# Moving the third and fourth layer-norm applications from the vector engine to the scalar engine

A Trainium2 kernel in raw Bass, reviewed for correctness before it was run.

## The reference

~~~python
import numpy as np
import jax
import jax.numpy as jnp
def _softmax(x, axis=-1):
    return jax.nn.softmax(x, axis=axis)
def _gelu(x):
    return jax.nn.gelu(x, approximate=True)
def _silu(x):
    return jax.nn.silu(x)
def _sigmoid(x):
    return jax.nn.sigmoid(x)
def _layernorm(x, axis=-1, eps=1e-05):
    m = jnp.mean(x, axis=axis, keepdims=True)
    v = jnp.var(x, axis=axis, keepdims=True)
    return (x - m) / jnp.sqrt(v + eps)
def _scatter_add(tgt, idx, src, axis=0):
    return tgt.at[idx].add(src)
def _segment_sum(src, seg, n):
    return jax.ops.segment_sum(src, seg, n)
kernel_name = 'mk_adj_resnorm_d4_adj_r2_8dc669'
def setup_inputs(seed: int=0):
    np.random.seed(seed)
    _w = jnp.asarray
    def _rec_inputs():
        import jax
        import jax.numpy as jnp
        _gk = jax.random.key(seed)
        x = -0.0003929 + 0.9999 * jax.random.normal(jax.random.fold_in(_gk, 1), (32, 256, 256), jnp.float32)
        _a = jax.random.bernoulli(jax.random.fold_in(_gk, 2), 0.0625, (32, 256, 256))
        _a = jnp.logical_or(_a, jnp.eye(256, dtype=bool))
        _af = _a.astype(jnp.float32)
        _af = _af * jax.random.uniform(jax.random.fold_in(_gk, 3), (32, 256, 256), jnp.float32, 0.05, 1)
        adj = _af
        _nm = jnp.ones((32, 256), dtype=bool)
        nodemask = _nm
        return (x, adj, nodemask)
    x, adj, nodemask = _rec_inputs()
    def _L0_gnn_setup():
        import jax, jax.numpy as jnp
        import numpy as np
        EPS = 1e-06
        key = jax.random.key(seed)
        k1, k2, k3 = jax.random.split(key, 3)
        B, N, F, O = (8, 2048, 256, 256)
        x = jax.random.normal(k1, (B, N, F), dtype=jnp.float32)
        adj = jax.random.uniform(k2, (B, N, N), dtype=jnp.float32)
        W = jax.random.normal(k3, (O, 2 * F), dtype=jnp.float32) * (1.0 / np.sqrt(2 * F))
        return {'x': x, 'adj': adj, 'W': W}
    _L0_gnn_all = _L0_gnn_setup()
    _L0_gnn_in = {k: v for k, v in _L0_gnn_all.items() if k in ('W',)}
    del _L0_gnn_all
    def _L1_gnn_setup():
        import jax, jax.numpy as jnp
        import numpy as np
        B, N, F_IN, F_HID, F_OUT = (32, 512, 256, 256, 256)
        def _gcn_layer(x, adj, W, b):
            support = jnp.einsum('bnf,fh->bnh', x, W)
            return jnp.einsum('bnm,bmh->bnh', adj, support) + b
        key = jax.random.key(seed)
        ks = jax.random.split(key, 8)
        def xavier(k, fan_in, fan_out):
            bound = float(np.sqrt(6.0 / (fan_in + fan_out)))
            return jax.random.uniform(k, (fan_in, fan_out), jnp.float32, -bound, bound)
        return {'batch_graph': jax.random.normal(ks[0], (B, N, F_IN), jnp.float32), 'adj': jax.random.uniform(ks[1], (B, N, N), jnp.float32), 'W1': xavier(ks[2], F_IN, F_HID), 'b1': jnp.zeros((F_HID,), jnp.float32), 'W2': xavier(ks[3], F_HID, F_HID), 'b2': jnp.zeros((F_HID,), jnp.float32), 'W3': xavier(ks[4], F_HID, F_OUT), 'b3': jnp.zeros((F_OUT,), jnp.float32)}
    _L1_gnn_all = _L1_gnn_setup()
    _L1_gnn_in = {k: v for k, v in _L1_gnn_all.items() if k in ('W1', 'b1', 'W2', 'b2', 'W3', 'b3')}
    del _L1_gnn_all
    def _L2_gnn_setup():
        import jax, jax.numpy as jnp
        import numpy as np
        HEADS = 8
        DIM_HEAD = 64
        LA = 0.33
        LD = 0.33
        LG = 0.33
        key = jax.random.key(seed)
        ks = jax.random.split(key, 6)
        B, N, D = (4, 512, 256)
        inner = HEADS * DIM_HEAD
        x = jax.random.normal(ks[0], (B, N, D), jnp.float32)
        mask = jax.random.uniform(ks[1], (B, N)) < 0.9
        adjacency_mat = (jax.random.uniform(ks[2], (B, N, N)) < 0.05).astype(jnp.float32)
        distance_mat = jax.random.uniform(ks[3], (B, N, N), jnp.float32) * 5.0
        W_qkv = jax.random.normal(ks[4], (D, inner * 3), jnp.float32) * 0.02
        W_out = jax.random.normal(ks[5], (inner, D), jnp.float32) * 0.02
        b_out = jnp.zeros((D,), jnp.float32)
        return {'x': x, 'mask': mask, 'adjacency_mat': adjacency_mat, 'distance_mat': distance_mat, 'W_qkv': W_qkv, 'W_out': W_out, 'b_out': b_out}
    _L2_gnn_all = _L2_gnn_setup()
    _L2_gnn_in = {k: v for k, v in _L2_gnn_all.items() if k in ('W_qkv', 'W_out', 'b_out')}
    del _L2_gnn_all
    def _L3_gnn_setup():
        import jax, jax.numpy as jnp
        import numpy as np
        IN_DIM = 256
        ATT_DIM = 64
        B, N = (4, 2048)
        key = jax.random.key(seed)
        k1, k2, k3, k4 = jax.random.split(key, 4)
        x = jax.random.normal(k1, (B, N, IN_DIM), dtype=jnp.float32)
        adj_matrix = (jax.random.uniform(k2, (B, N, N)) < 0.05).astype(jnp.float32)
        W_qk = jax.random.normal(k3, (2 * ATT_DIM, IN_DIM), dtype=jnp.float32) / np.sqrt(IN_DIM)
        W_v = jax.random.normal(k4, (IN_DIM, IN_DIM), dtype=jnp.float32) / np.sqrt(IN_DIM)
        return {'x': x, 'adj_matrix': adj_matrix, 'W_qk': W_qk, 'W_v': W_v}
    _L3_gnn_all = _L3_gnn_setup()
    _L3_gnn_in = {k: v for k, v in _L3_gnn_all.items() if k in ('W_qk', 'W_v')}
    del _L3_gnn_all
    return {'x': x, 'adj': adj, 'nodemask': nodemask, 'L0_gnn_W': _L0_gnn_in['W'], 'L1_gnn_W1': _L1_gnn_in['W1'], 'L1_gnn_b1': _L1_gnn_in['b1'], 'L1_gnn_W2': _L1_gnn_in['W2'], 'L1_gnn_b2': _L1_gnn_in['b2'], 'L1_gnn_W3': _L1_gnn_in['W3'], 'L1_gnn_b3': _L1_gnn_in['b3'], 'L2_gnn_W_qkv': _L2_gnn_in['W_qkv'], 'L2_gnn_W_out': _L2_gnn_in['W_out'], 'L2_gnn_b_out': _L2_gnn_in['b_out'], 'L3_gnn_W_qk': _L3_gnn_in['W_qk'], 'L3_gnn_W_v': _L3_gnn_in['W_v']}
def reference(x, adj, nodemask, L0_gnn_W, L1_gnn_W1, L1_gnn_b1, L1_gnn_W2, L1_gnn_b2, L1_gnn_W3, L1_gnn_b3, L2_gnn_W_qkv, L2_gnn_W_out, L2_gnn_b_out, L3_gnn_W_qk, L3_gnn_W_v):
    import jax
    import jax.numpy as jnp
    def _L0_gnn_ref(x, adj, W):
        import jax, jax.numpy as jnp
        import numpy as np
        EPS = 1e-06
        deg = jnp.sum(adj, axis=-1, keepdims=True)
        agg = jnp.einsum('bij,bjf->bif', adj, x) / jnp.maximum(deg, EPS)
        cat = jnp.concatenate([x, agg], axis=2)
        out = jnp.einsum('bnf,of->bno', cat, W)
        return jax.nn.relu(out)
    def _L1_gnn_ref(batch_graph, adj, W1, b1, W2, b2, W3, b3):
        import jax, jax.numpy as jnp
        import numpy as np
        B, N, F_IN, F_HID, F_OUT = (32, 512, 256, 256, 256)
        def _gcn_layer(x, adj, W, b):
            support = jnp.einsum('bnf,fh->bnh', x, W)
            return jnp.einsum('bnm,bmh->bnh', adj, support) + b
        x = jax.nn.relu(_gcn_layer(batch_graph, adj, W1, b1))
        x = jax.nn.relu(_gcn_layer(x, adj, W2, b2))
        out = _gcn_layer(x, adj, W3, b3)
        return out
    def _L2_gnn_ref(x, mask, adjacency_mat, distance_mat, W_qkv, W_out, b_out):
        import jax, jax.numpy as jnp
        import numpy as np
        HEADS = 8
        DIM_HEAD = 64
        LA = 0.33
        LD = 0.33
        LG = 0.33
        B, N, _ = x.shape
        scale = DIM_HEAD ** (-0.5)
        qkv = (x @ W_qkv).reshape(B, N, HEADS, 3, DIM_HEAD)
        q, k, v = (jnp.transpose(qkv[..., i, :], (0, 2, 1, 3)) for i in range(3))
        dots = jnp.einsum('bhid,bhjd->bhij', q, k) * scale
        big = jnp.finfo(dots.dtype).max
        m2 = mask[:, None, :, None] & mask[:, None, None, :]
        dots = jnp.where(m2, dots, -big)
        attn = jax.nn.softmax(dots, axis=-1) * LA
        adj = jnp.where(m2, adjacency_mat[:, None], 0.0)
        dist = jnp.where(m2, distance_mat[:, None], big)
        attn = attn + LG * adj + LD * jnp.exp(-dist)
        out = jnp.einsum('bhij,bhjd->bhid', attn, v)
        out = jnp.transpose(out, (0, 2, 1, 3)).reshape(B, N, HEADS * DIM_HEAD)
        return out @ W_out + b_out
    def _L3_gnn_ref(x, adj_matrix, W_qk, W_v):
        import jax, jax.numpy as jnp
        import numpy as np
        IN_DIM = 256
        ATT_DIM = 64
        B, N = (4, 2048)
        qk = jnp.einsum('bnd,ed->bne', x, W_qk)
        q, k = jnp.split(qk, 2, axis=-1)
        v = jnp.einsum('bnd,ed->bne', x, W_v)
        inv_scale = 1.0 / ATT_DIM ** 0.5
        scores = jnp.einsum('bnd,bmd->bnm', q, k) * inv_scale
        w = jnp.sum(scores * adj_matrix, axis=-1, keepdims=True)
        w = jax.nn.softmax(w, axis=1)
        return w * v
    x = _layernorm(x + _L0_gnn_ref(x, adj, L0_gnn_W), axis=-1)
    x = _layernorm(x + _L1_gnn_ref(x, adj, L1_gnn_W1, L1_gnn_b1, L1_gnn_W2, L1_gnn_b2, L1_gnn_W3, L1_gnn_b3), axis=-1)
    x = _layernorm(x + _L2_gnn_ref(x, nodemask, adj, adj, L2_gnn_W_qkv, L2_gnn_W_out, L2_gnn_b_out), axis=-1)
    x = _layernorm(x + _L3_gnn_ref(x, adj, L3_gnn_W_qk, L3_gnn_W_v), axis=-1)
    return x
_drawn_inputs = setup_inputs
def setup_inputs(seed=0):
    import zlib
    import numpy as np
    out = dict(_drawn_inputs(seed))
    spreads = {'L1_gnn_b1': (0.0, 0.1),
     'L1_gnn_b2': (0.0, 0.8),
     'L1_gnn_b3': (0.0, 2.0),
     'L2_gnn_b_out': (0.0, 0.8)}
    factors = {'L3_gnn_W_qk': 8.0, 'L3_gnn_W_v': 8.0}
    for name, (base, spread) in spreads.items():
        noise = np.random.default_rng([zlib.crc32(name.encode()), seed]).standard_normal(out[name].shape)
        drawn = base * np.exp(spread * noise) if base else spread * noise
        out[name] = jnp.asarray(drawn.astype(out[name].dtype))
    for name, factor in factors.items():
        out[name] = (out[name] * factor).astype(out[name].dtype)
    return out
~~~

## The kernel before

This version passed the check below.

Parts that the change does not touch are left out, as marked.

~~~python
from contextlib import ExitStack
import numpy as np
import concourse.bass as bass
from concourse import mybir
F32 = mybir.dt.float32
F32R = mybir.dt.float32r
ALU = mybir.AluOpType
ACT = mybir.ActivationFunctionType
AX = mybir.AxisListType
def graph_blocks_kernel(nc, x_d, adj_d, nodemask, xT_d, adjT_d, w0_d, w123_d, L1_b1, L1_b2, L1_b3, wqkv_d, wout_d,
                        L2_bout, w3_d, out):
    G, N, F = out.shape
    P = 128
    NT = N // P
    FT = F // P
    D = 64
    HEADS = wout_d.shape[0] * wout_d.shape[1] // D
    PAIRS = HEADS // 2
    INNER = HEADS * D
    LN_EPS, DEG_EPS = 1e-5, 1e-6
    MIX = 0.33
    ADJS = 4
    QK_SCALE = D ** -0.5
    BIG = 2.0 ** 100
    L3C = 2 * D + F
    HALF = 16
# ... lines 27 to 29 left out
    with ctx:
        def sb(name, shape, dt=F32):
            return ctx.enter_context(nc.sbuf_tensor(name, shape, dt))
        def sem(name):
            return ctx.enter_context(nc.semaphore(name))
        def sems(name, n=2):
            return [sem(f"{name}_{i}") for i in range(n)]
        w123_raw = sb("w123_raw", [P, 3, FT, F])
# ... lines 38 to 105 left out
        gate_col = sb("gate_col", [P, NT])
        x4_pre = sb("x4_pre", [P, NT, F])
        y_sb = sb("y_sb", [P, 2, NT, F])
        wout_raw = y_sb.rearrange("p b t f -> p (b t) f")
        early_sup, early_hidT = ([o[:, 2 * i:2 * i + 2] for o in oT] for i in range(2))
        def fT_of(g):
            return x3T if g == 1 else fT
        def sup_of(g):
            return early_sup if g == 1 else sup
        def hid_of(g):
            return x3_pre if g == 1 else hid
        def hidT_of(g):
            return early_hidT if g == 1 else hidT
        bn = sb("bn", [P, 4, NT, 6])
        mv = sb("mv", [P, 4, NT, 2])
        rstd = sb("rstd", [P, 4, NT])
        psum = ctx.enter_context(nc.psum_tensor("psum", [P, 8, 512], F32))
        SUP0 = 0
        SELF = 2
        AGG = 3
        GCN = 5
        X2T = 3
        VALUES = 6
        Y = 4
        X3T = 4
        PROJ3 = 0
        ADJK = 4
        GATE_ROW = 5
        GATE_COL = 5
        SUP = (5, 4, 1)
        HID = (1, 5)
        QK = (3, 6, 1, 0)
        SCORES = (2, 6, 4, 0)
        PROBT = ((6, 1), (7, 6), (2, 3), (5, 0))
        PV = (6, 7, 1, 0)
        MASK = 0
# ... lines 142 to 145 left out
        def halves(ap):
            return ap.rearrange("p (a b) -> p a b", a=2)
        dma_w0, dma_w123 = sems("dma_w0"), sems("dma_w123", 3)
        (dma_mask, dma_w3, dma_wqkv, dma_wout, dma_biases) = (
            sem(n) for n in ("dma_mask", "dma_w3", "dma_wqkv", "dma_wout", "dma_biases"))
        dma_x, dma_adj, dma_mask_row, dma_out = (sems(n) for n in ("dma_x", "dma_adj", "dma_mask_row", "dma_out"))
        dma_xT, dma_adjT = sems("dma_xT"), sems("dma_adjT")
        pool_const, pool_ident = sem("pool_const"), sem("pool_ident")
        pool_var, pool_rstd = sems("pool_var", 4), sems("pool_rstd", 4)
        (pe_mask, pe_w0, pe_w3, pe_xT, pe_adjT, pe_sup0, pe_self, pe_agg, pe_gcn, pe_x2T, pe_v,
         pe_qk, pe_scores, pe_probT, pe_pv, pe_y, pe_x3T, pe_proj3, pe_adjk, pe_gate_row, pe_gate_col) = (
            sem(n) for n in ("pe_mask", "pe_w0", "pe_w3", "pe_xT", "pe_adjT", "pe_sup0", "pe_self", "pe_agg",
                             "pe_gcn", "pe_x2T", "pe_v", "pe_qk", "pe_scores", "pe_probT", "pe_pv",
                             "pe_y", "pe_x3T", "pe_proj3", "pe_adjk", "pe_gate_row", "pe_gate_col"))
        pe_sup, pe_hid = sems("pe_sup", 3), sems("pe_hid")
        (act_w, act_mask, act_mask_fp, act_xT, act_adjT, act_deg, act_exp_adj, act_minus_big, act_sup0, act_self,
         act_x1_hi, act_x2T, act_v, act_qk, act_exp, act_probT, act_oT, act_x3T, act_qkv3, act_gate_exp,
         act_gate_col) = (
            sem(n) for n in ("act_w", "act_mask", "act_mask_fp", "act_xT", "act_adjT", "act_deg", "act_exp_adj",
                             "act_minus_big", "act_sup0", "act_self", "act_x1_hi", "act_x2T", "act_v", "act_qk",
                             "act_exp", "act_probT", "act_oT", "act_x3T", "act_qkv3", "act_gate_exp",
                             "act_gate_col"))
        act_sup, act_hid, act_hid_hi = sems("act_sup", 3), sems("act_hid"), sems("act_hid_hi")
        (dve_w, dve_xT, dve_adjT, dve_deg, dve_rdeg, dve_adj_sum, dve_extra, dve_sup0, dve_agg, dve_x1_pre,
         dve_x1_b3, dve_x1_lo, dve_x2_pre, dve_x2_bout, dve_x2T, dve_qk, dve_scores, dve_rsum, dve_prob, dve_oT,
         dve_x3_pre, dve_x3T, dve_k3_hi, dve_k3, dve_gate,
         dve_gate_shift, dve_gate_rsum, dve_gate_prob, dve_x4_pre, dve_y) = (
            sem(n) for n in ("dve_w", "dve_xT", "dve_adjT", "dve_deg", "dve_rdeg", "dve_adj_sum", "dve_extra",
                             "dve_sup0", "dve_agg", "dve_x1_pre", "dve_x1_b3", "dve_x1_lo", "dve_x2_pre",
                             "dve_x2_bout", "dve_x2T", "dve_qk", "dve_scores", "dve_rsum", "dve_prob", "dve_oT",
                             "dve_x3_pre", "dve_x3T", "dve_k3_hi", "dve_k3", "dve_gate", "dve_gate_shift",
                             "dve_gate_rsum", "dve_gate_prob", "dve_x4_pre", "dve_y"))
        dve_sup, dve_hid, dve_x = sems("dve_sup", 3), sems("dve_hid"), sems("dve_x", 3)
        dve_bn, dve_mv = sems("dve_bn", 4), sems("dve_mv", 4)
        def once(g):
            return min(g + 1, G)
        def nth(g, p):
            return min(PAIRS * g + p + 1, PAIRS * G)
        def nth2(g, p, i):
# ... lines 185 to 193 left out
        BIAS_DMAS = 4
        FIRST, LAST = 5, G + 1
        block = ctx.enter_context(nc.Block())
        @block.sync
        def _(sp):
            def fetch(dst, src, g, semaphore):
                sp.dma_start(dst[:, g % 2], src[bass.ds(g, 1)].rearrange("g p n f -> (g p) n f")) \
                    .then_inc(semaphore[g % 2], 16)
            def load_x(g):
# ... lines 203 to 207 left out
            def load_nodes(g):
                fetch(x_sb, x_d, g, dma_x)
                sp.dma_start(mask_row[:, g % 2], nodemask[bass.ds(g, 1)].broadcast_to([P, N])) \
                    .then_inc(dma_mask_row[g % 2], 16)
            def load_rest(g):
# ... lines 213 to 215 left out
            def load(g):
                reuse(sp, dve_x1_pre, once(g - 2))
                reuse(sp, dve_adjT, once(g - 2))
                reuse(sp, dve_xT, once(g - 2))
                reuse(sp, dve_adj_sum, once(g - 2))
                reuse(sp, act_deg, once(g - 2))
                reuse(sp, dve_extra, once(g - 2))
                reuse(sp, act_minus_big, once(g - 2))
                load_x(g)
                load_rest(g)
            def store(g):
                b = g % 2
                sp.wait_ge(dve_y, once(g))
                sp.dma_start(out_d[bass.ds(g, 1)].rearrange("g p n f -> (g p) n f"), y_sb[:, b]) \
                    .then_inc(dma_out[b], 16)
            sp.dma_start(mask_all_u8[:, :], nodemask).then_inc(dma_mask, 16)
            load_x(0)
            def load_w0(half):
                sp.dma_start(w0_raw[:, :, (1 - half) * F:(2 - half) * F], w0_d[half]).then_inc(dma_w0[half], 16)
            def load_w123(i):
                sp.dma_start(w123_raw[:, i], w123_d[i]).then_inc(dma_w123[i], 16)
            load_w0(0)
            load_w0(1)
# ... lines 239 to 245 left out
            load_w123(2)
            sp.dma_start(b1_col[:, :], L1_b1.rearrange("(k p) -> p k", p=P), allow_slow_non_contiguous=True) \
                .then_inc(dma_biases, 16)
            sp.dma_start(b2_col[:, :], L1_b2.rearrange("(k p) -> p k", p=P), allow_slow_non_contiguous=True) \
                .then_inc(dma_biases, 16)
            sp.dma_start(b3_row[:, :], L1_b3.rearrange("(a f) -> a f", a=1).broadcast_to([P, F])) \
                .then_inc(dma_biases, 16)
            sp.dma_start(bout_row[:, :], L2_bout.rearrange("(a f) -> a f", a=1).broadcast_to([P, F])) \
                .then_inc(dma_biases, 16)
            load_adj(1)
            load_nodes(1)
            sp.dma_start(wqkv_raw[:, :, :], wqkv_d).then_inc(dma_wqkv, 16)
            sp.dma_start(wout_raw[:, :, :], wout_d).then_inc(dma_wout, 16)
            sp.dma_start(w3_raw[:, :, :], w3_d).then_inc(dma_w3, 16)
            for k in range(2, G + 6):
                if live(k):
# ... lines 262 to 264 left out
            for b in range(2):
                sp.wait_ge(dma_out[b], 16 * (G // 2))
        @block.gpsimd
        def _(pool):
            nc.gpsimd.memset(one[:, :], 1.0)
            nc.gpsimd.memset(eps[:, :], LN_EPS)
            nc.gpsimd.memset(minus_half[:, :], -0.5).then_inc(pool_const, 1)
            nc.gpsimd.memset(ident[:, :], 0.0).then_inc(pool_ident, 1)
            pool.wait_ge(pool_ident, 1)
            nc.gpsimd.affine_select(out=ident[:, :], in_=ident[:, :], compare_op=ALU.not_equal, fill=1.0,
                                    base=0, pattern=[[-1, P]], channel_multiplier=1).then_inc(pool_ident, 1)
            pool.wait_ge(pool_const, 1)
            def norm_rstd(k, g):
                if not live(g):
                    return
                pool.wait_ge(dve_mv[k], once(g))
                nc.gpsimd.tensor_tensor(mv[:, k, :, 1], mv[:, k, :, 1], eps[:, :], ALU.add) \
                    .then_inc(pool_var[k], 1)
                pool.wait_ge(pool_var[k], once(g))
                nc.gpsimd.tensor_tensor(rstd[:, k], mv[:, k, :, 1], minus_half[:, :], ALU.pow) \
                    .then_inc(pool_rstd[k], 1)
            def slot(s):
                norm_rstd(3, s - 4)
                norm_rstd(1, s)
                norm_rstd(2, s - 2)
                norm_rstd(0, s + 1)
            def first_graphs():
                norm_rstd(0, 0)
# ... lines 293 to 316 left out
        def _(act):
            def copy(dst, src, scale=1.0):
                return nc.scalar.activation(dst, src, ACT.Copy, scale=scale)
            def weight_hi(dst, src):
                return copy(dst, src).then_inc(act_w, 1)
            def w0_hi(half):
                act.wait_ge(dma_w0[half], 16)
# ... lines 324 to 398 left out
            def x1_hi(g):
                if not live(g):
                    return
                act.wait_ge(dve_x[0], once(g))
                copy(fT_of(g)[0][:, :, :], x1[:, :, :]).then_inc(act_x1_hi, 1)
            def sup_hi(layer, g):
                if not live(g):
# ... lines 406 to 428 left out
            def values(g):
                if not live(g):
                    return
                act.wait_ge(pe_v, once(g))
                copy(v_sb[:, :, :], bank2(VALUES), scale=MIX).then_inc(act_v, 1)
            def qk_hi(g, p):
                if not live(g):
# ... lines 436 to 469 left out
            def gate_exps(g):
                if not live(g):
                    return
                act.wait_ge(dve_gate_shift, once(g))
                nc.scalar.activation(gate_exp[:, :], bank(GATE_ROW)[0:1, 0:N], ACT.Exp, bias=gate_shift[:, :],
                                     scale=-1.0, accum_out=gate_sum[:, :]).then_inc(act_gate_exp, 1)
            def gate_column(g):
                if not live(g):
                    return
                act.wait_ge(pe_gate_col, once(g))
                copy(gate_col[:, :], bank(GATE_COL)[:, 0:NT]).then_inc(act_gate_col, 1)
            def slot(s):
                probs_t(s - 3, 2, 0)
                probs_t(s - 3, 2, 1)
                hidden(0, s - 1)
                hidden_hi(0, s - 1)
                probs_t(s - 3, 3, 0)
                probs_t(s - 3, 3, 1)
# ... lines 488 to 497 left out
                hidden(1, s - 1)
                hidden_hi(1, s - 1)
                adj_exp(s)
                exps(s - 2, 1, 1)
                mask_bias(s - 1)
                adj_hi(s)
                sup_hi(2, s - 1)
                sup0_hi(s)
                values(s - 2)
                self_copy(s)
                qk_hi(s - 2, 3)
                gate_column(s - 4)
                probs_t(s - 2, 0, 0)
                probs_t(s - 2, 0, 1)
                probs_t(s - 2, 1, 0)
                probs_t(s - 2, 1, 1)
                x2_hi(s - 1)
                exps(s - 2, 2, 0)
                exps(s - 2, 2, 1)
                out_hi(s - 2, 0)
                x1_hi(s)
                x3_hi(s - 3)
                exps(s - 2, 3, 0)
                qk_hi(s - 1, 0)
# ... lines 522 to 526 left out
            def first_graphs():
# ... lines 528 to 624 left out
                probs_t(1, 0, 0)
                probs_t(1, 0, 1)
                probs_t(1, 1, 0)
                probs_t(1, 1, 1)
                exps(1, 2, 0)
                x2_hi(2)
                x3_hi(0)
                x1_hi(3)
                exps(1, 2, 1)
                exps(1, 3, 0)
                out_hi(1, 0)
                out_hi(1, 1)
                exps(1, 3, 1)
# ... lines 638 to 669 left out
                probs_t(2, 0, 1)
                x2_hi(3)
                probs_t(2, 1, 0)
                probs_t(2, 1, 1)
                exps(2, 2, 0)
                exps(2, 2, 1)
                x3_hi(1)
                x1_hi(4)
                out_hi(2, 0)
                out_hi(2, 1)
                exps(2, 3, 0)
                qk_hi(3, 0)
                exps(2, 3, 1)
# ... lines 683 to 685 left out
            def last_graphs():
                probs_t(G - 2, 2, 0)
                probs_t(G - 2, 2, 1)
                probs_t(G - 2, 3, 0)
                probs_t(G - 2, 3, 1)
                qk_hi(G - 1, 2)
                exps(G - 1, 0, 0)
                out_hi(G - 2, 2)
                exps(G - 1, 0, 1)
                out_hi(G - 2, 3)
                exps(G - 1, 1, 0)
                exps(G - 1, 1, 1)
                gate_exps(G - 3)
                qk_hi(G - 1, 3)
                probs_t(G - 1, 0, 0)
                gate_column(G - 3)
                probs_t(G - 1, 0, 1)
                probs_t(G - 1, 1, 0)
                probs_t(G - 1, 1, 1)
                exps(G - 1, 2, 0)
                exps(G - 1, 2, 1)
                x3_hi(G - 2)
                exps(G - 1, 3, 0)
                values(G - 1)
                exps(G - 1, 3, 1)
                tail_qkv(G - 2)
                out_hi(G - 1, 0)
                out_hi(G - 1, 1)
                probs_t(G - 1, 2, 0)
                probs_t(G - 1, 2, 1)
                probs_t(G - 1, 3, 0)
                probs_t(G - 1, 3, 1)
                out_hi(G - 1, 2)
                out_hi(G - 1, 3)
                gate_exps(G - 2)
                gate_column(G - 2)
                x3_hi(G - 1)
                tail_qkv(G - 1)
                gate_exps(G - 1)
                gate_column(G - 1)
            masks()
            first_graphs()
            for s in range(FIRST, LAST):
                slot(s)
            last_graphs()
        @block.vector
        def _(dve):
            V_ = nc.vector
            def f32(ap):
                return ap.bitcast(F32)
            def lo(dst, src, hi_part):
                return V_.tensor_tensor(dst, src, f32(hi_part), ALU.subtract)
            def weight_lo(dst, src, hi_part, number, last=True):
                dve.wait_ge(act_w, number)
                step = lo(dst, src, hi_part)
                if last:
                    step.then_inc(dve_w, 1)
# ... lines 743 to 754 left out
            def w3_lo():
                weight_lo(w3[1][:, :, :], w3_raw[:, :, :], w3[0][:, :, :], W_LAST)
            def norm_sums(k, src):
                for t in range(NT):
                    last = V_.bn_stats(out=bn[:, k, t], in_=src[:, t])
                last.then_inc(dve_bn[k], 1)
            def norm_stats(k, g):
# ... lines 762 to 769 left out
                if k == 3:
                    dve.wait_ge(dve_x4_pre, once(g))
                norm_sums(k, (x1_pre, x2_pre, x3_pre, x4_pre)[k])
            def norm_mean(k, g):
                if not live(g):
                    return
                dve.wait_ge(dve_bn[k], once(g))
                for t in range(NT):
                    last = V_.bn_aggr(out=mv[:, k, t], in_=bn[:, k, t])
                last.then_inc(dve_mv[k], 1)
            def norm_apply(k, g):
                if not live(g):
                    return
                dve.wait_ge(pool_rstd[k], once(g))
                if k == 2:
                    reuse(dve, dve_x4_pre, once(g - 1))
                src, dst = ((x1_pre, x1), (x2_pre, x2), (x3_pre, x3), (x4_pre, y_sb[:, g % 2]))[k]
                if k == 3:
                    reuse(dve, dma_out[g % 2], 16 * (g // 2))
                for t in range(NT):
                    last = V_.tensor_scalar(dst[:, t], src[:, t], mv[:, k, t, 0:1], rstd[:, k, t:t + 1],
                                            ALU.subtract, ALU.mult)
                last.then_inc(dve_y if k == 3 else dve_x[k], 1)
            def x_lo(g):
                if not live(g):
                    return
                dve.wait_ge(act_xT, once(g))
                lo(fT_of(g)[1][:, :, :], xT_sb[:, g % 2], fT_of(g)[0][:, :, :]).then_inc(dve_xT, 1)
            def adj_lo(g):
# ... lines 799 to 802 left out
            def degrees(g):
                if not live(g):
                    return
                dve.wait_ge(act_deg, once(g))
                V_.tensor_scalar(rdeg[:, :], deg[:, :], DEG_EPS, None, ALU.max).then_inc(dve_deg, 1)
                dve.wait_ge(dve_deg, once(g))
                V_.reciprocal(rdeg[:, :], rdeg[:, :]).then_inc(dve_rdeg, 1)
# ... lines 810 to 844 left out
            def relu_residual(g):
# ... lines 846 to 849 left out
                V_.scalar_tensor_tensor(out=x1_pre[:, :, :], in0=x1_pre[:, :, :], scalar=0.0, in1=x_sb[:, g % 2],
                                        op0=ALU.max, op1=ALU.add).then_inc(dve_x1_pre, 1)
            def bias_sum(dst, src, row):
                return V_.tensor_tensor(dst, src, row[:, :].unsqueeze(1).broadcast_to([P, NT, F]), ALU.add)
            def x1_bias(g):
                if not live(g):
                    return
                if g == 0:
                    dve.wait_ge(dma_biases, 16 * BIAS_DMAS)
                bias_sum(x1_b3[:, :, :], x1[:, :, :], b3_row).then_inc(dve_x1_b3, 1)
            def x2_bias(g):
                if not live(g):
                    return
                bias_sum(x2_bout[:, g % 2], x2[:, :, :], bout_row).then_inc(dve_x2_bout, 1)
            def x1_lo(g):
                if not live(g):
                    return
                dve.wait_ge(act_x1_hi, once(g))
                lo(fT_of(g)[1][:, :, :], x1[:, :, :], fT_of(g)[0][:, :, :]).then_inc(dve_x1_lo, 1)
            def sup_lo(layer, g):
                if not live(g):
                    return
                dve.wait_ge(act_sup[layer], once(g))
                lo(sup_of(g)[1][:, :, :], halves(bank(SUP[layer])), sup_of(g)[0][:, :, :]).then_inc(dve_sup[layer], 1)
            def hidden_lo(layer, g):
                if not live(g):
                    return
                dve.wait_ge(act_hid_hi[layer], once(g))
                lo(hidT_of(g)[1][:, :, :], hid_of(g)[:, :, :], hidT_of(g)[0][:, :, :]).then_inc(dve_hid[layer], 1)
            def gcn_out(g):
                if not live(g):
# ... lines 881 to 911 left out
            def probs(g, p, h):
# ... lines 913 to 916 left out
                for i in range(NT):
                    last = V_.scalar_tensor_tensor(out=prob[:, p % 2, i, h], in0=prob[:, p % 2, i, h],
                                                   scalar=rsum[:, p % 2, h, i:i + 1], in1=extra[:, g % 2, i],
                                                   op0=ALU.mult, op1=ALU.add)
                last.then_inc(dve_prob, 1)
            def out_lo(g, p):
                if not live(g):
                    return
                dve.wait_ge(act_oT, nth(g, p))
                lo(oT[1][:, p], bank(PV[p])[:, 0:N], oT[0][:, p]).then_inc(dve_oT, 1)
            def attention_out(g):
                if not live(g):
                    return
                dve.wait_ge(pe_y, once(g))
                dve.wait_ge(dve_x2_bout, once(g))
                V_.tensor_tensor(x3_pre[:, :, :], halves(bank(Y)), x2_bout[:, g % 2], ALU.add) \
                    .then_inc(dve_x3_pre, 1)
            def x3_lo(g):
                if not live(g):
                    return
                dve.wait_ge(act_x3T, once(g))
# ... lines 938 to 945 left out
            def tail_gate(g):
# ... lines 947 to 949 left out
                for t in range(NT):
                    last = V_.tensor_tensor_reduce(
                        out=gate_junk[:, t], in0=bank(ADJK)[:, t * P:(t + 1) * P].rearrange("p (a d) -> p a d", a=2),
                        in1=qkv3[:, t, 0:D].unsqueeze(1).broadcast_to([P, 2, D]), scale=-QK_SCALE, scalar=0.0,
                        op0=ALU.mult, op1=ALU.add, accum_out=minus_gate[:, t:t + 1])
                last.then_inc(dve_gate, 1)
            def gate_maximum(g):
                if not live(g):
                    return
                dve.wait_ge(pe_gate_row, once(g))
                V_.tensor_reduce(gate_shift[:, :], bank(GATE_ROW)[0:1, 0:N], AX.X, ALU.min).then_inc(dve_gate_shift, 1)
            def gate_probs(g):
                if not live(g):
                    return
                dve.wait_ge(act_gate_exp, once(g))
                V_.reciprocal(gate_rsum[:, :], gate_sum[:, :]).then_inc(dve_gate_rsum, 1)
                dve.wait_ge(dve_gate_rsum, once(g))
                V_.tensor_scalar(gate_prob[:, :], gate_exp[:, :], gate_rsum[:, :], None, ALU.mult) \
                    .then_inc(dve_gate_prob, 1)
            def tail_out(g):
                if not live(g):
                    return
                dve.wait_ge(act_gate_col, once(g))
                reuse(dve, dve_y, once(g - 1))
                for t in range(NT):
                    last = V_.scalar_tensor_tensor(out=x4_pre[:, t], in0=qkv3[:, t, 2 * D:L3C],
                                                   scalar=gate_col[:, t:t + 1], in1=x3[:, t],
                                                   op0=ALU.mult, op1=ALU.add)
                last.then_inc(dve_x4_pre, 1)
            def slot(s):
                scores(s - 4, 0, 0)
# ... lines 981 to 993 left out
                probs(s - 4, 0, 0)
                probs(s - 4, 0, 1)
                degrees(s - 2)
                hidden_lo(1, s - 3)
                adj_sum(s - 2)
                recip_sums(s - 4, 1)
                norm_apply(3, s - 7)
                probs(s - 4, 1, 0)
                attention_out(s - 5)
                adj_lo(s - 2)
                sup_lo(2, s - 3)
                norm_stats(2, s - 5)
                probs(s - 4, 1, 1)
# ... lines 1007 to 1012 left out
                relu_residual(s - 2)
                norm_apply(1, s - 3)
                qk_lo(s - 4, 3)
                tail_out(s - 6)
                norm_stats(0, s - 2)
                norm_mean(0, s - 2)
                norm_apply(2, s - 5)
                scores(s - 4, 2, 0)
                scores(s - 4, 2, 1)
                norm_apply(0, s - 2)
                x2_lo(s - 3)
                scores(s - 4, 3, 0)
                scores(s - 4, 3, 1)
# ... lines 1026 to 1044 left out
            def first_graphs():
# ... lines 1046 to 1124 left out
                scores(0, 2, 1)
                norm_apply(1, 1)
                scores(0, 3, 0)
                scores(0, 3, 1)
# ... lines 1129 to 1139 left out
                adj_sum(2)
                qk_lo(1, 1)
                out_lo(0, 1)
                adj_extra(2)
            def last_graphs():
                scores(G - 3, 0, 0)
                norm_apply(3, G - 6)
                hidden_lo(0, G - 2)
                out_lo(G - 4, 2)
                scores(G - 3, 0, 1)
                scores(G - 3, 1, 0)
                gate_maximum(G - 5)
                out_lo(G - 4, 3)
# ... lines 1153 to 1175 left out
                aggregate(G - 1)
                norm_apply(1, G - 2)
                relu_residual(G - 1)
                norm_stats(0, G - 1)
                tail_out(G - 5)
                qk_lo(G - 3, 3)
                norm_apply(2, G - 4)
                norm_mean(0, G - 1)
                scores(G - 3, 2, 0)
                scores(G - 3, 2, 1)
                norm_apply(0, G - 1)
                x2_lo(G - 2)
                scores(G - 3, 3, 0)
# ... lines 1189 to 1218 left out
                recip_sums(G - 2, 0)
                adj_extra(G - 1)
                out_lo(G - 3, 3)
                probs(G - 2, 0, 0)
                probs(G - 2, 0, 1)
                qk_lo(G - 2, 2)
                norm_apply(3, G - 5)
                hidden_lo(1, G - 1)
                recip_sums(G - 2, 1)
                attention_out(G - 3)
                norm_stats(2, G - 3)
                sup_lo(2, G - 1)
                probs(G - 2, 1, 0)
# ... lines 1232 to 1235 left out
                norm_mean(1, G - 1)
                qk_lo(G - 2, 3)
                tail_out(G - 4)
                norm_apply(1, G - 1)
                norm_stats(3, G - 4)
                scores(G - 2, 2, 0)
                norm_apply(2, G - 3)
                scores(G - 2, 2, 1)
                x2_lo(G - 1)
                scores(G - 2, 3, 0)
                norm_mean(3, G - 4)
                scores(G - 2, 3, 1)
                x3_lo(G - 3)
# ... lines 1249 to 1253 left out
                probs(G - 2, 3, 0)
                probs(G - 2, 3, 1)
                qk_lo(G - 1, 0)
                qk_lo(G - 1, 1)
                out_lo(G - 2, 1)
                tail_k(G - 3)
                norm_apply(3, G - 4)
                scores(G - 1, 0, 0)
                qk_lo(G - 1, 2)
                scores(G - 1, 0, 1)
                tail_gate(G - 3)
                scores(G - 1, 1, 0)
                out_lo(G - 2, 2)
# ... lines 1267 to 1277 left out
                qk_lo(G - 1, 3)
                norm_stats(2, G - 2)
                tail_out(G - 3)
                norm_mean(2, G - 2)
                scores(G - 1, 2, 0)
                scores(G - 1, 2, 1)
                norm_apply(2, G - 2)
                scores(G - 1, 3, 0)
                scores(G - 1, 3, 1)
                recip_sums(G - 1, 2)
                x3_lo(G - 2)
                norm_stats(3, G - 3)
                probs(G - 1, 2, 0)
# ... lines 1291 to 1297 left out
                out_lo(G - 1, 1)
                tail_gate(G - 2)
                out_lo(G - 1, 2)
                out_lo(G - 1, 3)
                gate_maximum(G - 2)
                x2_bias(G - 1)
                norm_apply(3, G - 3)
                gate_probs(G - 2)
                attention_out(G - 1)
                norm_stats(2, G - 1)
                norm_mean(2, G - 1)
                tail_out(G - 2)
                norm_apply(2, G - 1)
                x3_lo(G - 1)
                norm_stats(3, G - 2)
                norm_mean(3, G - 2)
                tail_k(G - 1)
                tail_gate(G - 1)
                gate_maximum(G - 1)
                gate_probs(G - 1)
                norm_apply(3, G - 2)
                tail_out(G - 1)
                norm_stats(3, G - 1)
                norm_mean(3, G - 1)
                norm_apply(3, G - 1)
            first_graphs()
            for s in range(FIRST, LAST):
                slot(s)
            last_graphs()
        @block.tensor
        def _(pe):
            mm = nc.tensor.matmul
            HI, LO = 0, 1
            ALL = ((0, 0), (0, 1), (1, 0))
            LEFT_LATE = (((0, 0), (0, 1)), ((1, 0),))
            RIGHT_LATE = (((0, 0), (1, 0)), ((0, 1),))
            def product(dst, terms, passes=ALL, opens=True, closes=True):
                steps = [(left[a], right[b]) for left, right in terms for a, b in passes]
                for n, (left, right) in enumerate(steps):
                    last = mm(dst, left, right, start=opens and n == 0, stop=closes and n == len(steps) - 1)
                return last
            def cut(parts, *index):
                return [a[index] for a in parts]
            A = slice(None)
            def block_of(i, size=P):
                return slice(i * size, (i + 1) * size)
            def transpose_tiles(dst, src):
                for r in range(2):
                    for t in range(2):
# ... lines 1347 to 1349 left out
            def keep_busy(free_bank, count):
                for _ in range(count):
                    nc.tensor.transpose(bank(free_bank)[:, 0:P], ident[:, :], ident[:, :])
            def nodes_product(dst, left, right, part, late=LEFT_LATE):
                for t in range(NT):
                    last = product(dst[:, t * F:(t + 1) * F],
# ... lines 1356 to 1413 left out
            def support(layer, g, part):
# ... lines 1415 to 1424 left out
                else:
                    if layer == 1:
                        pe.wait_ge(dve_hid[0], once(g))
                    if layer == 2:
                        pe.wait_ge(dve_hid[1], once(g))
                last = nodes_product(bank(SUP[layer]), hidT_of(g), [w[:, layer] for w in w123], part)
                if part == LO:
                    last.then_inc(pe_sup[layer], 1)
            def hidden(layer, g, part):
# ... lines 1434 to 1440 left out
                else:
                    pe.wait_ge(dve_sup[layer], once(g))
                if layer == 0:
                    last = nodes_product(bank(HID[0]), [w[:, 0] for w in w123], sup_of(g), part, RIGHT_LATE)
# ... lines 1445 to 1448 left out
            def gcn_out(g, part):
# ... lines 1450 to 1453 left out
                else:
                    pe.wait_ge(dve_sup[2], once(g))
                last = nodes_product(bank(GCN), [a[:, g % ADJS] for a in adjT], sup_of(g), part, RIGHT_LATE)
                if part == LO:
                    last.then_inc(pe_gcn, 1)
            def x2_transpose(g):
                if not live(g):
                    return
                pe.wait_ge(dve_x[1], once(g))
                transpose_tiles(bank(X2T), x2).then_inc(pe_x2T, 1)
            def values(g, part):
                if not live(g):
# ... lines 1466 to 1565 left out
            def project_out(g, part):
                if not live(g):
                    return
                if part == HI:
# ... lines 1570 to 1572 left out
                    pe.wait_ge(dve_oT, nth(g, 0))
                else:
                    pe.wait_ge(dve_oT, nth(g, 3))
                for t in range(NT):
# ... lines 1577 to 1579 left out
                if part == LO:
                    last.then_inc(pe_y, 1)
            def x3_transpose(g):
                if not live(g):
                    return
                pe.wait_ge(dve_scores, nth2(g + 1, 2, 1))
                pe.wait_ge(dve_x[2], once(g))
                transpose_tiles(bank(X3T), x3).then_inc(pe_x3T, 1)
            def tail_project(g, part):
                if not live(g):
                    return
                if part == HI:
                    weights(g, W_LAST)
                    pe.wait_ge(act_x3T, once(g))
                    pe.wait_ge(dve_scores, nth2(g + 1, 3, 1))
                else:
                    pe.wait_ge(dve_x3T, once(g))
                for t in range(NT):
# ... lines 1598 to 1623 left out
            def gate_column(g):
                if not live(g):
                    return
                pe.wait_ge(dve_gate_prob, once(g))
                pe.wait_ge(act_gate_exp, once(g))
                pe.wait_ge(dve_x2_pre, once(g + 3))
# ... lines 1630 to 1893 left out
_INS = ["x", "adj", "nodemask", "xT", "adjT", "w0", "w123", "L1_gnn_b1", "L1_gnn_b2", "L1_gnn_b3", "wqkv", "wout",
        "L2_gnn_b_out", "w3"]
def kernel(**inputs):
# ... lines 1897 to 1914 left out
    for name in _INS:
        a = _np.ascontiguousarray(inputs[name])
        arrays[f"in_{name}"] = a
        args.append(nc.dram_tensor(f"in_{name}", a.shape, _mybir.dt.from_np(a.dtype), kind="ExternalInput").ap())
    args.append(nc.dram_tensor("out_0", out_shape, F32, kind="ExternalOutput").ap())
# ... lines 1920 to 1923 left out
~~~

## The change

The vector engine carries most of the elementwise work, so the change takes the last two layer-norm applications off it. GpSimd extends its `rstd` step by computing `centre = -mean * rstd`. The scalar engine then forms `x * rstd + centre` with one `ACT.Identity` activation per node tile. New semaphores `pool_centre`, `act_x3` and `act_y` replace `dve_x[2]` and `dve_y`, and waits are added for `x3_pre` and `x3`.

~~~diff
--- before.py
+++ after.py
@@ -118,8 +118,10 @@
             return early_hidT if g == 1 else hidT
         bn = sb("bn", [P, 4, NT, 6])
         mv = sb("mv", [P, 4, NT, 2])
         rstd = sb("rstd", [P, 4, NT])
+        minus_mean = sb("minus_mean", [P, 2, NT])
+        centre = sb("centre", [P, 2, NT])
         psum = ctx.enter_context(nc.psum_tensor("psum", [P, 8, 512], F32))
         SUP0 = 0
         SELF = 2
         AGG = 3
@@ -151,8 +153,10 @@
         dma_x, dma_adj, dma_mask_row, dma_out = (sems(n) for n in ("dma_x", "dma_adj", "dma_mask_row", "dma_out"))
         dma_xT, dma_adjT = sems("dma_xT"), sems("dma_adjT")
         pool_const, pool_ident = sem("pool_const"), sem("pool_ident")
         pool_var, pool_rstd = sems("pool_var", 4), sems("pool_rstd", 4)
+        pool_minus, pool_centre = sems("pool_minus"), sems("pool_centre")
+        act_x3, act_y = sem("act_x3"), sem("act_y")
         (pe_mask, pe_w0, pe_w3, pe_xT, pe_adjT, pe_sup0, pe_self, pe_agg, pe_gcn, pe_x2T, pe_v,
          pe_qk, pe_scores, pe_probT, pe_pv, pe_y, pe_x3T, pe_proj3, pe_adjk, pe_gate_row, pe_gate_col) = (
             sem(n) for n in ("pe_mask", "pe_w0", "pe_w3", "pe_xT", "pe_adjT", "pe_sup0", "pe_self", "pe_agg",
                              "pe_gcn", "pe_x2T", "pe_v", "pe_qk", "pe_scores", "pe_probT", "pe_pv",
@@ -168,15 +172,15 @@
         act_sup, act_hid, act_hid_hi = sems("act_sup", 3), sems("act_hid"), sems("act_hid_hi")
         (dve_w, dve_xT, dve_adjT, dve_deg, dve_rdeg, dve_adj_sum, dve_extra, dve_sup0, dve_agg, dve_x1_pre,
          dve_x1_b3, dve_x1_lo, dve_x2_pre, dve_x2_bout, dve_x2T, dve_qk, dve_scores, dve_rsum, dve_prob, dve_oT,
          dve_x3_pre, dve_x3T, dve_k3_hi, dve_k3, dve_gate,
-         dve_gate_shift, dve_gate_rsum, dve_gate_prob, dve_x4_pre, dve_y) = (
+         dve_gate_shift, dve_gate_rsum, dve_gate_prob, dve_x4_pre) = (
             sem(n) for n in ("dve_w", "dve_xT", "dve_adjT", "dve_deg", "dve_rdeg", "dve_adj_sum", "dve_extra",
                              "dve_sup0", "dve_agg", "dve_x1_pre", "dve_x1_b3", "dve_x1_lo", "dve_x2_pre",
                              "dve_x2_bout", "dve_x2T", "dve_qk", "dve_scores", "dve_rsum", "dve_prob", "dve_oT",
                              "dve_x3_pre", "dve_x3T", "dve_k3_hi", "dve_k3", "dve_gate", "dve_gate_shift",
-                             "dve_gate_rsum", "dve_gate_prob", "dve_x4_pre", "dve_y"))
-        dve_sup, dve_hid, dve_x = sems("dve_sup", 3), sems("dve_hid"), sems("dve_x", 3)
+                             "dve_gate_rsum", "dve_gate_prob", "dve_x4_pre"))
+        dve_sup, dve_hid, dve_x = sems("dve_sup", 3), sems("dve_hid"), sems("dve_x")
         dve_bn, dve_mv = sems("dve_bn", 4), sems("dve_mv", 4)
         def once(g):
             return min(g + 1, G)
         def nth(g, p):
@@ -224,9 +228,9 @@
                 load_x(g)
                 load_rest(g)
             def store(g):
                 b = g % 2
-                sp.wait_ge(dve_y, once(g))
+                sp.wait_ge(act_y, once(g))
                 sp.dma_start(out_d[bass.ds(g, 1)].rearrange("g p n f -> (g p) n f"), y_sb[:, b]) \
                     .then_inc(dma_out[b], 16)
             sp.dma_start(mask_all_u8[:, :], nodemask).then_inc(dma_mask, 16)
             load_x(0)
@@ -282,8 +286,15 @@
                     .then_inc(pool_var[k], 1)
                 pool.wait_ge(pool_var[k], once(g))
                 nc.gpsimd.tensor_tensor(rstd[:, k], mv[:, k, :, 1], minus_half[:, :], ALU.pow) \
                     .then_inc(pool_rstd[k], 1)
+                if k >= 2:
+                    nc.gpsimd.tensor_scalar(minus_mean[:, k - 2], mv[:, k, :, 0], -1.0, None, ALU.mult) \
+                        .then_inc(pool_minus[k - 2], 1)
+                    pool.wait_ge(pool_minus[k - 2], once(g))
+                    pool.wait_ge(pool_rstd[k], once(g))
+                    nc.gpsimd.tensor_tensor(centre[:, k - 2], minus_mean[:, k - 2], rstd[:, k], ALU.mult) \
+                        .then_inc(pool_centre[k - 2], 1)
             def slot(s):
                 norm_rstd(3, s - 4)
                 norm_rstd(1, s)
                 norm_rstd(2, s - 2)
@@ -477,8 +488,21 @@
                 if not live(g):
                     return
                 act.wait_ge(pe_gate_col, once(g))
                 copy(gate_col[:, :], bank(GATE_COL)[:, 0:NT]).then_inc(act_gate_col, 1)
+            def norm_apply(k, g):
+                if not live(g):
+                    return
+                act.wait_ge(pool_centre[k - 2], once(g))
+                if k == 2:
+                    reuse(act, dve_x4_pre, once(g - 1))
+                if k == 3:
+                    reuse(act, dma_out[g % 2], 16 * (g // 2))
+                src, dst = ((x3_pre, x3), (x4_pre, y_sb[:, g % 2]))[k - 2]
+                for t in range(NT):
+                    last = nc.scalar.activation(dst[:, t], src[:, t], ACT.Identity,
+                                                bias=centre[:, k - 2, t:t + 1], scale=rstd[:, k, t:t + 1])
+                last.then_inc(act_y if k == 3 else act_x3, 1)
             def slot(s):
                 probs_t(s - 3, 2, 0)
                 probs_t(s - 3, 2, 1)
                 hidden(0, s - 1)
@@ -500,8 +524,9 @@
                 adj_exp(s)
                 exps(s - 2, 1, 1)
                 mask_bias(s - 1)
                 adj_hi(s)
+                norm_apply(3, s - 5)
                 sup_hi(2, s - 1)
                 sup0_hi(s)
                 values(s - 2)
                 self_copy(s)
@@ -511,8 +536,9 @@
                 probs_t(s - 2, 0, 1)
                 probs_t(s - 2, 1, 0)
                 probs_t(s - 2, 1, 1)
                 x2_hi(s - 1)
+                norm_apply(2, s - 3)
                 exps(s - 2, 2, 0)
                 exps(s - 2, 2, 1)
                 out_hi(s - 2, 0)
                 x1_hi(s)
@@ -627,8 +653,9 @@
                 probs_t(1, 1, 0)
                 probs_t(1, 1, 1)
                 exps(1, 2, 0)
                 x2_hi(2)
+                norm_apply(2, 0)
                 x3_hi(0)
                 x1_hi(3)
                 exps(1, 2, 1)
                 exps(1, 3, 0)
@@ -672,8 +699,9 @@
                 probs_t(2, 1, 0)
                 probs_t(2, 1, 1)
                 exps(2, 2, 0)
                 exps(2, 2, 1)
+                norm_apply(2, 1)
                 x3_hi(1)
                 x1_hi(4)
                 out_hi(2, 0)
                 out_hi(2, 1)
@@ -688,8 +716,9 @@
                 probs_t(G - 2, 2, 1)
                 probs_t(G - 2, 3, 0)
                 probs_t(G - 2, 3, 1)
                 qk_hi(G - 1, 2)
+                norm_apply(3, G - 4)
                 exps(G - 1, 0, 0)
                 out_hi(G - 2, 2)
                 exps(G - 1, 0, 1)
                 out_hi(G - 2, 3)
@@ -703,13 +732,15 @@
                 probs_t(G - 1, 1, 0)
                 probs_t(G - 1, 1, 1)
                 exps(G - 1, 2, 0)
                 exps(G - 1, 2, 1)
+                norm_apply(2, G - 2)
                 x3_hi(G - 2)
                 exps(G - 1, 3, 0)
                 values(G - 1)
                 exps(G - 1, 3, 1)
                 tail_qkv(G - 2)
+                norm_apply(3, G - 3)
                 out_hi(G - 1, 0)
                 out_hi(G - 1, 1)
                 probs_t(G - 1, 2, 0)
                 probs_t(G - 1, 2, 1)
@@ -718,12 +749,15 @@
                 out_hi(G - 1, 2)
                 out_hi(G - 1, 3)
                 gate_exps(G - 2)
                 gate_column(G - 2)
+                norm_apply(2, G - 1)
                 x3_hi(G - 1)
                 tail_qkv(G - 1)
+                norm_apply(3, G - 2)
                 gate_exps(G - 1)
                 gate_column(G - 1)
+                norm_apply(3, G - 1)
             masks()
             first_graphs()
             for s in range(FIRST, LAST):
                 slot(s)
@@ -780,17 +814,13 @@
             def norm_apply(k, g):
                 if not live(g):
                     return
                 dve.wait_ge(pool_rstd[k], once(g))
-                if k == 2:
-                    reuse(dve, dve_x4_pre, once(g - 1))
-                src, dst = ((x1_pre, x1), (x2_pre, x2), (x3_pre, x3), (x4_pre, y_sb[:, g % 2]))[k]
-                if k == 3:
-                    reuse(dve, dma_out[g % 2], 16 * (g // 2))
+                src, dst = ((x1_pre, x1), (x2_pre, x2))[k]
                 for t in range(NT):
                     last = V_.tensor_scalar(dst[:, t], src[:, t], mv[:, k, t, 0:1], rstd[:, k, t:t + 1],
                                             ALU.subtract, ALU.mult)
-                last.then_inc(dve_y if k == 3 else dve_x[k], 1)
+                last.then_inc(dve_x[k], 1)
             def x_lo(g):
                 if not live(g):
                     return
                 dve.wait_ge(act_xT, once(g))
@@ -927,8 +957,9 @@
             def attention_out(g):
                 if not live(g):
                     return
                 dve.wait_ge(pe_y, once(g))
+                reuse(dve, act_x3, once(g - 1))
                 dve.wait_ge(dve_x2_bout, once(g))
                 V_.tensor_tensor(x3_pre[:, :, :], halves(bank(Y)), x2_bout[:, g % 2], ALU.add) \
                     .then_inc(dve_x3_pre, 1)
             def x3_lo(g):
@@ -969,9 +1000,10 @@
             def tail_out(g):
                 if not live(g):
                     return
                 dve.wait_ge(act_gate_col, once(g))
-                reuse(dve, dve_y, once(g - 1))
+                reuse(dve, act_y, once(g - 1))
+                dve.wait_ge(act_x3, once(g))
                 for t in range(NT):
                     last = V_.scalar_tensor_tensor(out=x4_pre[:, t], in0=qkv3[:, t, 2 * D:L3C],
                                                    scalar=gate_col[:, t:t + 1], in1=x3[:, t],
                                                    op0=ALU.mult, op1=ALU.add)
@@ -996,9 +1028,8 @@
                 degrees(s - 2)
                 hidden_lo(1, s - 3)
                 adj_sum(s - 2)
                 recip_sums(s - 4, 1)
-                norm_apply(3, s - 7)
                 probs(s - 4, 1, 0)
                 attention_out(s - 5)
                 adj_lo(s - 2)
                 sup_lo(2, s - 3)
@@ -1015,9 +1046,8 @@
                 qk_lo(s - 4, 3)
                 tail_out(s - 6)
                 norm_stats(0, s - 2)
                 norm_mean(0, s - 2)
-                norm_apply(2, s - 5)
                 scores(s - 4, 2, 0)
                 scores(s - 4, 2, 1)
                 norm_apply(0, s - 2)
                 x2_lo(s - 3)
@@ -1142,9 +1172,8 @@
                 out_lo(0, 1)
                 adj_extra(2)
             def last_graphs():
                 scores(G - 3, 0, 0)
-                norm_apply(3, G - 6)
                 hidden_lo(0, G - 2)
                 out_lo(G - 4, 2)
                 scores(G - 3, 0, 1)
                 scores(G - 3, 1, 0)
@@ -1178,9 +1207,8 @@
                 relu_residual(G - 1)
                 norm_stats(0, G - 1)
                 tail_out(G - 5)
                 qk_lo(G - 3, 3)
-                norm_apply(2, G - 4)
                 norm_mean(0, G - 1)
                 scores(G - 3, 2, 0)
                 scores(G - 3, 2, 1)
                 norm_apply(0, G - 1)
@@ -1221,9 +1249,8 @@
                 out_lo(G - 3, 3)
                 probs(G - 2, 0, 0)
                 probs(G - 2, 0, 1)
                 qk_lo(G - 2, 2)
-                norm_apply(3, G - 5)
                 hidden_lo(1, G - 1)
                 recip_sums(G - 2, 1)
                 attention_out(G - 3)
                 norm_stats(2, G - 3)
@@ -1238,9 +1265,8 @@
                 tail_out(G - 4)
                 norm_apply(1, G - 1)
                 norm_stats(3, G - 4)
                 scores(G - 2, 2, 0)
-                norm_apply(2, G - 3)
                 scores(G - 2, 2, 1)
                 x2_lo(G - 1)
                 scores(G - 2, 3, 0)
                 norm_mean(3, G - 4)
@@ -1256,9 +1282,8 @@
                 qk_lo(G - 1, 0)
                 qk_lo(G - 1, 1)
                 out_lo(G - 2, 1)
                 tail_k(G - 3)
-                norm_apply(3, G - 4)
                 scores(G - 1, 0, 0)
                 qk_lo(G - 1, 2)
                 scores(G - 1, 0, 1)
                 tail_gate(G - 3)
@@ -1280,9 +1305,8 @@
                 tail_out(G - 3)
                 norm_mean(2, G - 2)
                 scores(G - 1, 2, 0)
                 scores(G - 1, 2, 1)
-                norm_apply(2, G - 2)
                 scores(G - 1, 3, 0)
                 scores(G - 1, 3, 1)
                 recip_sums(G - 1, 2)
                 x3_lo(G - 2)
@@ -1300,27 +1324,23 @@
                 out_lo(G - 1, 2)
                 out_lo(G - 1, 3)
                 gate_maximum(G - 2)
                 x2_bias(G - 1)
-                norm_apply(3, G - 3)
                 gate_probs(G - 2)
                 attention_out(G - 1)
                 norm_stats(2, G - 1)
                 norm_mean(2, G - 1)
                 tail_out(G - 2)
-                norm_apply(2, G - 1)
                 x3_lo(G - 1)
                 norm_stats(3, G - 2)
                 norm_mean(3, G - 2)
                 tail_k(G - 1)
                 tail_gate(G - 1)
                 gate_maximum(G - 1)
                 gate_probs(G - 1)
-                norm_apply(3, G - 2)
                 tail_out(G - 1)
                 norm_stats(3, G - 1)
                 norm_mean(3, G - 1)
-                norm_apply(3, G - 1)
             first_graphs()
             for s in range(FIRST, LAST):
                 slot(s)
             last_graphs()
@@ -1582,9 +1602,9 @@
             def x3_transpose(g):
                 if not live(g):
                     return
                 pe.wait_ge(dve_scores, nth2(g + 1, 2, 1))
-                pe.wait_ge(dve_x[2], once(g))
+                pe.wait_ge(act_x3, once(g))
                 transpose_tiles(bank(X3T), x3).then_inc(pe_x3T, 1)
             def tail_project(g, part):
                 if not live(g):
                     return
~~~

## The check

The check is the build for the chip, then a run in the instruction-level simulator with its race detector on. The run must end, and the outputs must be finite and agree with the reference within bounds. The ways it can end:

A. it passes
B. a data race: two accesses to the same memory (SBUF, PSUM or DRAM) that nothing orders, a PSUM bank conflict among them
C. a semaphore race: a wait that different increments can meet, or an increment or clear that is not ordered with a wait and can change what the wait sees
D. deadlock or hang: instructions wait on each other for ever, whether the build finds the cycle, the simulator stops, or the run times out
E. NaN or inf turns up in an output or on the way
F. wrong values: finite, but they differ from the reference by more than the check allows
G. a read of memory that was never written or still holds another tile's data, or an access out of bounds
H. the build refuses the kernel: no space, an operand or instruction that the hardware rules do not allow, or a check of the builder such as low-precision accumulation
I. the chip stops the program with an error

## The review, before the run

The main risk is that the ordering around the moved calls must now hold across engines. The second is that each new wait in the in-order scalar queue may close a cycle.

**Buffers**
- `x3_pre`: the vector engine writes it in `attention_out(g)` and the scalar engine reads it in `norm_apply(2, g)`. The next write is held by `reuse(dve, act_x3, once(g - 1))`. Its early use as `hid_of(1)` precedes `attention_out(0)`, as before.
- `x3`: the tensor engine waits `act_x3`, and `tail_out` now has `dve.wait_ge(act_x3, once(g))`. The overwrite waits `reuse(act, dve_x4_pre, once(g - 1))`. The transpose read is covered because `x3_hi(g)` precedes `norm_apply(2, g + 1)` on the scalar queue.
- `x4_pre`: `tail_out(g)` waits `act_y >= once(g - 1)`, so the previous graph has been read.
- `y_sb`: the write waits `dma_out[g % 2] >= 16 * (g // 2)`, which for g=2 is 16, meaning store 0 has landed. The store waits `act_y`. The alias `wout_raw` is last read long before `dve_mv[3]` reaches 1.
- `mv`, `rstd`, `minus_mean`, `centre`: the vector engine no longer waits `pool_rstd` for k>=2. The chain is `pool_centre` → scalar apply → `act_x3`/`act_y` → `attention_out(g+1)`/`tail_out(g+1)` → `norm_mean(k, g+1)` → `dve_mv` → GpSimd. It orders every rewrite after the last read.
- GpSimd waits on `pool_minus` and `pool_rstd` before the product, so `pool_centre` also covers the scalar engine's read of `rstd`.

**Counts**
- Scalar k=2 covers 0 and 1 in `first_graphs`, 2..G-3 in slots 5..G, then G-2 and G-1.
- Scalar k=3 covers 0..G-5 in slots, then G-4, G-3, G-2 and G-1.
- The removed vector calls add up to all graphs for both k, so none is left to index the two-entry tuple. Each new semaphore has one incrementing engine.

**Deadlock**
- Scalar slot t pairs with vector slot t+2. `norm_apply(3, t-5)` needs `norm_mean(3, t-5)`, which lies before the old vector apply. The vector work ahead of that point needs `exps(t-2,1,1)`, which is earlier on the scalar queue.
- `norm_apply(2, s-3)` follows `x2_hi(s-1)`, which already needs vector `norm_apply(1, s-1)`. `norm_mean(2, s-3)` must be in the omitted lines just before that.
- `tail_out(t-4)` needs `act_y` for t-5, issued before `gate_column(t-4)`, which it also awaits.
- `norm_apply(2, 0)` and `norm_apply(2, 1)` sit directly before `x3_hi`, which already depended on the same normalisation.
- In the tail, `norm_apply(3, G-4)` follows `probs_t(G-2, 3, 1)`, and the vector probabilities it needs come after `norm_mean(3, G-4)`. The last three applications follow their statistics in visible order.

**Least trusted place**
- `norm_apply(3, G-3)` precedes `out_hi(G-1, 0)`. If vector `norm_mean(3, G-3)` came after `out_lo(G-1, 0)`, which waits `act_oT`, the two engines would block each other.
- Both calls are in seven omitted lines. `norm_stats(3, G-3)` comes just before that gap, after `x3_lo(G-2)`. The mean most likely follows within a couple of operations, ahead of the output pieces.
- Tensor order also matters: `x2_transpose(s-1)` must precede `x3_transpose(s-3)`. The latter waits for later scores, so this is very likely.

**Build and numerics**
- Space grows by two 16-byte-per-partition tiles, and the semaphore total stays near 136.
- The Trainium skill's page "ScalarE: Activation LUTs" allows per-partition scale and bias, applied as one fused multiply-add.
- Row means are small beside the spread, so `x * rstd - mean * rstd` loses nothing that matters in fp32.
- All operands are written before use.

Chances: A 86%, B 4%, C 1%, D 5%, E 0.5%, F 1%, G 0.5%, H 1.5%, I 0.5%.

Forecast: A

## The result

The version passed the check. It also gave the right result on a Trainium2 chip.

## Why

The version passes because each order that the moved calls need is given by a wait or a chain of waits. Each scalar call also sits where its inputs come from work that cannot depend on it.

**`x3_pre` and `x3`.** The scalar engine reads `x3_pre` in `norm_apply(2, g)`. The next writer, `attention_out(g + 1)`, is held by `reuse(dve, act_x3, once(g - 1))`. The same order also appears to follow without that line: `project_out(g + 1)` waits on `dve_oT`, `out_lo` waits on `act_oT`, and `out_hi(g + 1, 0)` stands after `norm_apply(2, g)` on the scalar queue. The line states the order directly; the kernel was not run without it. `x3` is guarded both ways: `pe.wait_ge(act_x3, once(g))` before the transpose, and `reuse(act, dve_x4_pre, once(g - 1))` before the overwrite. The body of `reuse` is left out.

**`centre`, `rstd`, `mv`.** The scalar engine waits `pool_centre[k - 2]`. GpSimd raises it only after `pool.wait_ge(pool_minus[k - 2], once(g))` and `pool.wait_ge(pool_rstd[k], once(g))`, so `rstd` is covered as well. A wait on `pool_rstd` alone would have left `centre` unordered (not run). `norm_mean(k, g + 1)` rewrites `mv` and raises `dve_mv`, which GpSimd awaits before it rewrites the others. That call follows `attention_out(g + 1)` or `tail_out(g + 1)`, which wait on `act_x3` or `act_y` of graph g.

**`y_sb`.** The write waits `dma_out[g % 2]`, and the store waits `act_y`. `wout_raw` shares these bytes, and its vector reader is ordered through `dve_mv[3]`.

**Coverage.** Scalar k=2 handles graphs 0 and 1, then 2 to G-3 in slots 5 to G, then G-2 and G-1. Scalar k=3 handles 0 to G-5 in slots, then G-4 to G-1. One vector call left behind would have indexed past the tuple `((x1_pre, x1), (x2_pre, x2))[k]`.

**Cycles, k=2.** The old version passed, so `norm_mean(k, g)` stood before the removed vector apply. For k=2 in the slots, no `norm_mean(2, s - 5)` shows between the omitted lines 1007 to 1012 and the removed call, though `norm_stats(2, s - 5)` shows before them. The mean is therefore in that gap, ahead of vector `norm_apply(1, s - 3)`. The scalar `x2_hi` just before `norm_apply(2, s - 3)` already needed that x2, so the wait for the statistics adds no cycle. The call's other new wait, `reuse(act, dve_x4_pre, once(g - 1))`, is met by `tail_out(s - 4)`. On the scalar queue `qk_hi(s - 2, 3)`, `gate_column(s - 4)` and `norm_apply(3, s - 5)`, which that call or the `qk_lo` just before it needs, all stand earlier in the slot.

**Cycles, `act_y`.** `tail_out(g)` needs `act_y` of g-1 and `act_gate_col` of g. On the scalar queue, `norm_apply(3, s - 5)` precedes `gate_column(s - 4)`. The drain keeps this order: G-4 before `gate_column(G - 3)`, G-3 before `gate_column(G - 2)`, and G-2 before `gate_column(G - 1)`.

**Cycles, the tight place.** On the scalar queue `norm_apply(3, G - 3)` stands before `out_hi(G - 1, 0)`. On the vector queue, `norm_mean(3, G - 3)` and `out_lo(G - 1, 0)` both fall in the omitted lines 1291 to 1297. Were the mean second, the vector engine would wait at `out_lo` for `act_oT`, and the scalar engine would wait at `norm_apply` for a `centre` that depends on the mean. The run ended, so the mean comes first.

**Numbers.** `x * rstd + (-mean * rstd)` is the same normalisation rearranged, and the outputs agreed.

The evidence does not settle how much slack any of these orders has in time. It also does not show whether `dve.wait_ge(act_x3, once(g))` in `tail_out` is strictly needed. `gate_column(g)`, which raises `act_gate_col`, stands after `norm_apply(2, g)` on the scalar queue in the slots and the drain, so that wait may add nothing.

## On a chip

This version also gave the right result on a Trainium2 chip, but that does not show every timing between engines to be safe. The Trainium skill's page "GPSIMD Engine Reference" says that consecutive Pool instructions are no barrier between Q7 cores, which matters when one core reads partitions that another wrote. The product here is elementwise, and the code's waits on `pool_minus` and `pool_rstd` make the product wait for its inputs.

## The review in hindsight

The forecast was right. Two steps decided it. The call counts showed every graph covered once on the scalar engine and no stray call on the vector engine. The chain `pool_centre` → scalar apply → `act_x3`/`act_y` → next `norm_mean` closed the reuse of the small statistics tiles.

It also picked the correct place to doubt, `norm_apply(3, G-3)` before `out_hi(G-1, 0)`, and described the cycle that a later mean would have caused.

Three of the gaps that remain are these. The scalar engine's new wait on `dve_x4_pre` in `norm_apply(2, g)` is not traced for a cycle. The `act_y` argument is worked only for the slots ("`tail_out(t-4)` needs `act_y` for t-5"), although the drain lists that same order visibly and is where slot pairing stops holding. The GpSimd queue is not traced either. `slot` runs `norm_rstd(3, s - 4)` before `norm_rstd(1, s)`, and its k=3 input now depends indirectly on scalar progress through `act_y`. None of the three caused a hang in the run.

## What to carry to other kernels

When work moves from one in-order engine to another, list every buffer that the work reads or writes, and find a semaphore for the read, for the overwrite and for the rewrite of its small operands. Then place each new wait in its queue, and check that the producer does not come after anything that needs later work of the waiting engine, in the prologue and the drain as well as in the steady loop. An old version that passed bounds where the producer stood, but only as far as the old consumer's position.
